# A change to a kernel

A Trainium2 kernel in raw Bass. Each change is traced through the code before it is run; then its result is given, and at the end why.

## The inputs

The reference program's inputs, by name, type and shape:

~~~text
L0_attn_resid_pre: float32 [8, 512, 256]
L0_attn_Wq: float32 [2048, 256]
L0_attn_Wk: float32 [2048, 256]
L0_attn_Wv: float32 [2048, 256]
L0_attn_Wo: float32 [256, 2048]
L0_ffn_weight: float32 [256, 256]
L0_ffn_scale: float32 [256]
L1_attn_Wq: float32 [256, 256]
L1_attn_Wk: float32 [256, 256]
L1_attn_Wv: float32 [256, 256]
L1_attn_Wo: float32 [256, 256]
L1_attn_rms_w: float32 [256]
L1_ffn_router_weight: float32 [8, 256]
L1_ffn_gate_up_proj: float32 [8, 352, 256]
L1_ffn_down_proj: float32 [8, 256, 176]
L1_ffn_sh_gate_w: float32 [704, 256]
L1_ffn_sh_up_w: float32 [704, 256]
L1_ffn_sh_down_w: float32 [256, 704]
L1_ffn_shared_gate_w: float32 [1, 256]
~~~

## The kernel

This version passes the check below. Parts that the changes do not touch are left out, as marked.

~~~python
from contextlib import ExitStack
import numpy as np
import concourse.bass as bass
from concourse import mybir
F32 = mybir.dt.float32
F32R = mybir.dt.float32r
ALU = mybir.AluOpType
ACT = mybir.ActivationFunctionType
AX = mybir.AxisListType
P = 128
D = 256
KC = D // P
S = 512
T = S // P
H0 = 16
DH = 128
PAIRS = H0 // 2
CLIP = 1024.0
MASKED = 1e30
BIG = 3e38
PASSES = ((1, 0), (0, 1), (0, 0))
HI, LO = 0, 1
class Space:
    def __init__(self, nc, stack, prefix):
        self.nc, self.stack, self.prefix = nc, stack, prefix
    def sb(self, name, shape, dt=F32):
        return self.stack.enter_context(self.nc.sbuf_tensor(self.prefix + name, shape, dt))
    def ps(self, name, shape, dt=F32):
        return self.stack.enter_context(self.nc.psum_tensor(self.prefix + name, shape, dt))
    def sem(self, name):
        return self.stack.enter_context(self.nc.semaphore(self.prefix + name))
def softmax_attention(nc, x_tokens, x_t, w_heads, slopes, y_scratch):
    batches = x_tokens.shape[0] - 1
    with ExitStack() as stack:
        m = Space(nc, stack, "attention_")
        w_qk = m.sb("w_qk", [P, H0 * 2 * 2 * KC * DH], F32R)
        w_v = [m.sb(f"w_v_{x}", [P, KC, H0 * DH], F32R) for x in ("hi", "lo")]
        w_o = [m.sb(f"w_o_{x}", [P, H0 * D], F32R) for x in ("hi", "lo")]
        split_weights(nc, w_heads, w_qk, w_v, w_o)
        attend(nc, m, batches, x_tokens, x_t, slopes, y_scratch, w_qk, w_v, w_o)
def split_weights(nc, w_heads, w_qk, w_v, w_o):
    SLOTS = 4
    QK, V, O = 2 * KC * DH, KC * DH, D
    with ExitStack() as stack:
        m = Space(nc, stack, "attention_split_")
        raw = [m.sb(f"raw_{i}", [P, QK + V + O]) for i in range(SLOTS)]
        loaded = [m.sem(f"raw_loaded_{i}") for i in range(SLOTS)]
        high_done = m.sem("w_high_done")
        low_done = m.sem("w_low_done")
        block = stack.enter_context(nc.Block())
        def parts(h, part):
            yield w_qk[:, (2 * h + part) * QK:(2 * h + part + 1) * QK], 0, QK
            yield w_v[part][:, :, h * DH:(h + 1) * DH], QK, V
            yield w_o[part][:, h * O:(h + 1) * O], QK + V, O
        def piece(i, at, n):
            r = raw[i][:, at:at + n]
            return r.rearrange("p (c n) -> p c n", c=KC) if n == V and at == QK else r
        @block.sync
        def _(sp):
            for h in range(H0):
                if h >= SLOTS:
                    sp.wait_ge(low_done, h - SLOTS + 1)
                sp.dma_start(raw[h % SLOTS][:], w_heads[h]).then_inc(loaded[h % SLOTS], 16)
        @block.scalar
        def _(act):
            for h in range(H0):
                act.wait_ge(loaded[h % SLOTS], 16 * (h // SLOTS + 1))
                for n, (dst, at, size) in enumerate(parts(h, HI)):
                    last = act.activation(dst, piece(h % SLOTS, at, size), ACT.Copy)
                last.then_inc(high_done, 1)
        @block.vector
        def _(dve):
            for h in range(H0):
                dve.wait_ge(high_done, h + 1)
                for (dst, at, size), (high, _, _) in zip(parts(h, LO), parts(h, HI)):
                    last = dve.tensor_tensor(dst, piece(h % SLOTS, at, size), high.bitcast(F32), ALU.subtract)
                last.then_inc(low_done, 1)
def attend(nc, m, batches, x_tokens, x_t, slopes, y_scratch, w_qk, w_v, w_o):
    QK = 2 * KC * DH
    stage = [m.sb(f"w_stage_{s}", [P, 2, 2, KC, DH], F32R) for s in "ab"]
    xt_raw = m.sb("xt_raw", [P, KC, S])
    xt = [m.sb(f"xt_{x}", [P, KC, S], F32R) for x in ("hi", "lo")]
    y = m.sb("y_tokens", [P, T, D])
    q = [[m.sb(f"q_{s}_{x}", [P, S], F32R) for x in ("hi", "lo")] for s in "ab"]
    k = [[m.sb(f"k_{s}_{x}", [P, S], F32R) for x in ("hi", "lo")] for s in "ab"]
    v = [m.sb(f"v_{x}", [P, T, 2 * DH], F32R) for x in ("hi", "lo")]
    z = [m.sb(f"z_{x}", [P, S], F32R) for x in ("hi", "lo")]
    pt = [m.sb(f"probs_t_{x}", [P, T, S], F32R) for x in ("hi", "lo")]
    WIDTH = [(t + 1) * P for t in range(T)]
    AT = [sum(WIDTH[:t]) for t in range(T)]
    probs = m.sb("probs", [P, sum(WIDTH)])
    distance = m.sb("distance", [P, S])
    bias = [m.sb(f"bias_{s}", [P, S]) for s in "ab"]
    slope = m.sb("slope", [P, H0])
    ident = m.sb("ident", [P, P])
    count = bias[0][:].bitcast(mybir.dt.int32)
    zeros = m.sb("zeros", [P, 2], F32R)
    low = m.sb("lowest", [P, 2 * T])
    total = m.sb("total", [P, 2 * T])
    inverse = m.sb("inverse", [P, 2 * T])
    scores = [m.ps(f"scores_{i}", [P, S]) for i in range(2)]
    turned = [m.ps(f"turned_{i}", [P, S]) for i in range(2)]
    proj = [m.ps(f"proj_{i}", [P, S]) for i in range(2)]
    out = [m.ps(f"out_{i}", [P, 2, D]) for i in range(2)]
    consts = m.sem("consts")
    stage_in = [m.sem(f"stage_{s}_in") for s in "ab"]
    xt_in, x_in = m.sem("xt_in"), m.sem("x_in")
    xt_high, xt_split = m.sem("xt_high"), m.sem("xt_split")
    proj_ready, proj_high, proj_low = m.sem("proj_ready"), m.sem("proj_high"), m.sem("proj_low")
    scores_ready, scores_clipped = m.sem("scores_ready"), m.sem("scores_clipped")
    biased, exp_done, inverse_done = m.sem("biased"), m.sem("exp_done"), m.sem("inverse_done")
    dve_passed, pool_passed = m.sem("dve_passed"), m.sem("pool_passed")
    bias_ready, probs_ready = m.sem("bias_ready"), m.sem("probs_ready")
    turned_ready, turned_high, turned_low = m.sem("turned_ready"), m.sem("turned_high"), m.sem("turned_low")
    out_ready, y_ready, y_stored = m.sem("out_ready"), m.sem("y_ready"), m.sem("y_stored")
    STEP = 8
    Q_B, K_B, V_0, V_1, Z_A, Q_A, K_A, Z_B = range(STEP)
    AHEAD = 2
    FREE = 2
    HEAD_UNIT = STEP // 2
    block = m.stack.enter_context(nc.Block())
    def numbers(eng, b, i):
        return eng.snap(b * (PAIRS * STEP) + i * STEP)
    @block.sync
    def _(sp):
        def weights(head):
            return w_qk[:, bass.ds(head * (2 * QK), 2 * QK)]
        def load_stage(slot, src):
            dst = stage[slot][:].rearrange("p a b c d -> p (a b c d)")
            sp.dma_start(dst.bitcast(F32), src.bitcast(F32)).then_inc(stage_in[slot], 16)
        def tokens(dram):
            return dram.rearrange("(t p) d -> p t d", p=P)
        sp.dma_start(xt_raw[:], x_t[0]).then_inc(xt_in, 16)
        load_stage(0, weights(0))
        load_stage(1, weights(1))
        sp.dma_start(slope[:], slopes).then_inc(consts, 16)
        sp.dma_start(y[:], tokens(x_tokens[0])).then_inc(x_in, 16)
        def step(n, next_a, next_b):
            sp.wait_ge(proj_ready, n + 2)
            load_stage(0, weights(next_a))
            sp.wait_ge(proj_ready, n + AHEAD + K_B + 1)
            load_stage(1, weights(next_b))
        with sp.Fori(0, batches) as b:
            sp.wait_ge(xt_split, b + 1)
            sp.dma_start(xt_raw[:], x_t[b + 1]).then_inc(xt_in, 16)
            with sp.Fori(0, PAIRS - 1) as i:
                step(numbers(sp, b, i), 2 * i + 2, 2 * i + 3)
            step(numbers(sp, b, PAIRS - 1), 0, 1)
            sp.wait_ge(y_ready, b + 1)
            sp.dma_start(tokens(y_scratch[b]), y[:]).then_inc(y_stored, 16)
            sp.wait_ge(y_stored, 16 * b + 16)
            sp.dma_start(y[:], tokens(x_tokens[b + 1])).then_inc(x_in, 16)
        sp.wait_ge(xt_in, 16 * (batches + 1))
        sp.wait_ge(x_in, 16 * (batches + 1))
        for s in range(2):
            sp.wait_ge(stage_in[s], 16 * (batches * PAIRS + 1))
    @block.gpsimd
    def _(pool):
        pool.memset(ident[:], 0.0).then_inc(consts, 1)
        pool.memset(zeros[:].bitcast(F32), 0.0).then_inc(consts, 1)
        pool.iota(count[:], pattern=[[-1, S]], base=S - P, channel_multiplier=0).then_inc(consts, 1)
        pool.wait_ge(consts, 16 + 3)
        pool.affine_select(ident[:], ident[:], compare_op=ALU.not_equal, fill=1.0, base=0,
                           pattern=[[-1, P]], channel_multiplier=1).then_inc(consts, 1)
        pool.tensor_copy(distance[:], count[:]).then_inc(consts, 1)
        pool.wait_ge(consts, 16 + 5)
        pool.affine_select(distance[:], distance[:], compare_op=ALU.is_ge, fill=MASKED, base=S - P,
                           pattern=[[-1, S]], channel_multiplier=1).then_inc(consts, 1)
        pool.wait_ge(consts, 16 + 6)
        def head_bias(slot, head):
            s = slope[:, bass.ds(head, 1)].broadcast_to([P, S])
            pool.tensor_tensor(bias[slot][:], distance[:], s, ALU.mult).then_inc(bias_ready, HEAD_UNIT)
        def normalise(tile, slot):
            for t in range(T):
                pool.wait_ge(inverse_done, tile + t + 1)
                pool.sem_inc(pool_passed, 1)
                p = probs[:, AT[t]:AT[t] + WIDTH[t]]
                pool.tensor_scalar(p, p, inverse[:, slot * T + t:slot * T + t + 1], 1.0,
                                   ALU.mult, ALU.mult).then_inc(probs_ready, 1)
        head_bias(0, 0)
        head_bias(1, 1)
        normalise(0, 0)
        def step(n, next_a, next_b):
            pool.wait_ge(biased, n + T)
            head_bias(0, next_a)
            normalise(n + T, 1)
            pool.wait_ge(biased, n + 2 * T)
            head_bias(1, next_b)
            normalise(n + 2 * T, 0)
        with pool.Fori(0, batches) as b:
            with pool.Fori(0, PAIRS - 1) as i:
                step(numbers(pool, b, i), 2 * i + 2, 2 * i + 3)
            step(numbers(pool, b, PAIRS - 1), 0, 1)
    @block.tensor
    def _(pe):
        def projection(unit, slot, which):
            for n, (a, b) in enumerate((p, c) for c in range(KC) for p in PASSES):
                last = pe.matmul(proj[unit % 2][:], stage[slot][:, a[0], which, b], xt[a[1]][:, b],
                                 start=(n == 0), stop=(n == 3 * KC - 1))
            last.then_inc(proj_ready, 1)
        def values(half, col):
            for t in range(2):
                at = (2 * half + t) * P
                for n, (a, c) in enumerate((p, c) for c in range(KC) for p in PASSES):
                    last = pe.matmul(proj[half][:, t * 2 * DH:(t + 1) * 2 * DH], xt[a[0]][:, c, at:at + P],
                                     w_v[a[1]][:, c, bass.ds(col, 2 * DH)],
                                     start=(n == 0), stop=(n == 3 * KC - 1))
            last.then_inc(proj_ready, 1)
        def score_tile(slot, t):
            for n, a in enumerate(PASSES):
                last = pe.matmul(scores[t % 2][:, 0:WIDTH[t]], q[slot][a[0]][:, t * P:(t + 1) * P],
                                 k[slot][a[1]][:, 0:WIDTH[t]], start=(n == 0), stop=(n == 2))
            last.then_inc(scores_ready, 1)
        def turn(tile, tiles=range(T)):
            for t in tiles:
                pe.wait_ge(probs_ready, tile + t + 1)
                pe.wait_ge(turned_low, tile + t - 1 + FREE)
                for c in range(t + 1):
                    last = pe.transpose(turned[t % 2][:, c * P:(c + 1) * P],
                                        probs[:, AT[t] + c * P:AT[t] + (c + 1) * P], ident[:])
                last.then_inc(turned_ready, 1)
        def attended(unit, slot):
            for c in range(T):
                for n, a in enumerate(PASSES):
                    last = pe.matmul(proj[unit % 2][:, c * P:S], v[a[0]][:, c, slot * DH:(slot + 1) * DH],
                                     pt[a[1]][:, c, c * P:S], start=(c == 0 and n == 0),
                                     stop=(c == T - 1 and n == 2))
            last.then_inc(proj_ready, 1)
        def project_out(col, tiles=range(T)):
            for t in tiles:
                for a in PASSES:
                    last = pe.matmul(out[t // 2][:, t % 2], z[a[0]][:, t * P:(t + 1) * P],
                                     w_o[a[1]][:, bass.ds(col, D)], start=False, stop=False,
                                     skip_group_check=True)
            return last
        def clear_out():
            for bank in out:
                pe.matmul(bank[:, 0, 0:2], w_qk[:, 0:P], zeros[:], start=True, stop=True,
                          skip_group_check=True)
        def free_bank(n, unit):
            pe.wait_ge(proj_low, n + AHEAD + unit - 1)
        pe.wait_ge(consts, 16 + 6)
        pe.wait_ge(xt_split, 1)
        pe.wait_ge(stage_in[0], 16)
        projection(0, 0, 0)
        projection(1, 0, 1)
        clear_out()
        pe.wait_ge(proj_low, 2)
        for t in range(T):
            if t >= 2:
                pe.wait_ge(scores_clipped, t - 1)
            score_tile(0, t)
        def step(b, n, i, last_pair):
            def scores_of(slot, tile, tiles):
                for t in tiles:
                    pe.wait_ge(scores_clipped, tile + t - 1)
                    score_tile(slot, t)
            pe.wait_ge(stage_in[1], 2 * n + 16)
            for unit, which in ((Q_B, 0), (K_B, 1)):
                free_bank(n, unit)
                projection(unit, 1, which)
            free_bank(n, V_0)
            values(0, i * (2 * DH))
            turn(n)
            free_bank(n, V_1)
            values(1, i * (2 * DH))
            pe.wait_ge(proj_low, n + AHEAD + K_B + 1)
            scores_of(1, n + T, (0, 1))
            free_bank(n, Z_A)
            pe.wait_ge(proj_low, n + AHEAD + V_1 + 1)
            pe.wait_ge(turned_low, n + T + FREE)
            attended(Z_A, 0)
            scores_of(1, n + T, (2, 3))
            pe.wait_ge(stage_in[0], 2 * n + 32)
            if last_pair:
                pe.wait_ge(xt_split, b + 2)
            for unit, which in ((Q_A, 0), (K_A, 1)):
                free_bank(n, unit)
                projection(unit, 0, which)
            turn(n + T, (0, 1))
            pe.wait_ge(proj_low, n + AHEAD + Z_A + 1)
            project_out(i * (2 * D), (0, 1))
            turn(n + T, (2, 3))
            project_out(i * (2 * D), (2, 3))
            pe.wait_ge(proj_low, n + AHEAD + K_A + 1)
            scores_of(0, n + 2 * T, (0, 1))
            free_bank(n, Z_B)
            pe.wait_ge(turned_low, n + 2 * T + FREE)
            attended(Z_B, 1)
            scores_of(0, n + 2 * T, (2, 3))
            pe.wait_ge(proj_low, n + AHEAD + Z_B + 1)
            last = project_out(i * (2 * D) + D)
            if last_pair:
                last.then_inc(out_ready, 1)
        with pe.Fori(0, batches) as b:
            with pe.Fori(0, PAIRS - 1) as i:
                step(b, numbers(pe, b, i), i, False)
            step(b, numbers(pe, b, PAIRS - 1), PAIRS - 1, True)
            pe.wait_ge(y_ready, b + 1)
            clear_out()
    NEGATIVE_SCALE = -1.0 / DH ** 0.5
    def unit_target(number, unit):
        bank = proj[number % 2][:]
        if unit in (V_0, V_1):
            t = 2 * (unit - V_0)
            return bank.rearrange("p (t n) -> p t n", t=2), [x[:, t:t + 2] for x in v], 1.0
        if unit in (Q_A, Q_B):
            return bank, [x[:] for x in q[unit == Q_B]], NEGATIVE_SCALE
        if unit in (K_A, K_B):
            return bank, [x[:] for x in k[unit == K_B]], 1.0
        return bank, [x[:] for x in z], 1.0
    @block.scalar
    def _(act):
        def split_x(b):
            act.wait_ge(xt_in, 16 * b + 16)
            act.activation(xt[HI][:], xt_raw[:], ACT.Copy).then_inc(xt_high, 1)
        def unit_high(number, unit, before=0):
            bank, dst, scale = unit_target(number, unit)
            act.wait_ge(proj_ready, before + number + 1)
            act.activation(dst[HI], bank, ACT.Copy, scale=scale).then_inc(proj_high, 1)
        def exponentials(tile, slot, t):
            act.wait_ge(biased, tile + t + 1)
            p = probs[:, AT[t]:AT[t] + WIDTH[t]]
            c = slot * T + t
            act.activation(p, p, ACT.Exp, bias=low[:, c:c + 1], scale=-1.0,
                           accum_out=total[:, c:c + 1]).then_inc(exp_done, 1)
        def turned_to_high(tile):
            for t in range(T):
                act.wait_ge(turned_ready, tile + t + 1)
                act.activation(pt[HI][:, 0:t + 1, t * P:(t + 1) * P],
                               turned[t % 2][:, 0:WIDTH[t]].rearrange("p (c n) -> p c n", c=t + 1),
                               ACT.Copy).then_inc(turned_high, 1)
        split_x(0)
        for number, unit in enumerate((Q_A, K_A)):
            unit_high(number, unit)
        for t in range(T):
            exponentials(0, 0, t)
        def step(b, n, last_pair):
            unit_high(AHEAD + Q_B, Q_B, n)
            unit_high(AHEAD + K_B, K_B, n)
            unit_high(AHEAD + V_0, V_0, n)
            turned_to_high(n)
            unit_high(AHEAD + V_1, V_1, n)
            if last_pair:
                split_x(b + 1)
            exponentials(n + T, 1, 0)
            exponentials(n + T, 1, 1)
            unit_high(AHEAD + Z_A, Z_A, n)
            exponentials(n + T, 1, 2)
            unit_high(AHEAD + Q_A, Q_A, n)
            exponentials(n + T, 1, 3)
            unit_high(AHEAD + K_A, K_A, n)
            turned_to_high(n + T)
            exponentials(n + 2 * T, 0, 0)
            exponentials(n + 2 * T, 0, 1)
            unit_high(AHEAD + Z_B, Z_B, n)
            exponentials(n + 2 * T, 0, 2)
            exponentials(n + 2 * T, 0, 3)
        with act.Fori(0, batches) as b:
            with act.Fori(0, PAIRS - 1) as i:
                step(b, numbers(act, b, i), False)
            step(b, numbers(act, b, PAIRS - 1), True)
    @block.vector
    def _(dve):
        def split_x(b):
            dve.wait_ge(xt_high, b + 1)
            dve.tensor_tensor(xt[LO][:], xt_raw[:], xt[HI][:].bitcast(F32), ALU.subtract).then_inc(xt_split, 1)
        def unit_low(number, unit, before=0):
            bank, dst, scale = unit_target(number, unit)
            dve.wait_ge(proj_high, before + number + 1)
            high = dst[HI].bitcast(F32)
            if scale == 1.0:
                dve.tensor_tensor(dst[LO], bank, high, ALU.subtract).then_inc(proj_low, 1)
            else:
                dve.scalar_tensor_tensor(dst[LO], bank, scale, high, ALU.mult, ALU.subtract).then_inc(proj_low, 1)
        def clip(tile, t, first=False):
            dve.wait_ge(scores_ready, tile + t + 1)
            if not first:
                dve.wait_ge(turned_ready, tile + t - T + 1)
            dve.tensor_scalar(probs[:, AT[t]:AT[t] + WIDTH[t]], scores[t % 2][:, 0:WIDTH[t]], CLIP, -CLIP,
                              ALU.min, ALU.max).then_inc(scores_clipped, 1)
        def add_bias(tile, slot, t, biases):
            if t == 0:
                dve.wait_ge(bias_ready, biases)
            dve.wait_ge(scores_clipped, tile + t + 1)
            dve.sem_inc(dve_passed, 1)
            p = probs[:, AT[t]:AT[t] + WIDTH[t]]
            c = slot * T + t
            dve.tensor_tensor_reduce(p, p, bias[slot][:, S - WIDTH[t]:S], 1.0, BIG, ALU.add, ALU.min,
                                     low[:, c:c + 1]).then_inc(biased, 1)
        def invert(tile, slot, t):
            dve.wait_ge(exp_done, tile + t + 1)
            c = slot * T + t
            dve.reciprocal(inverse[:, c:c + 1], total[:, c:c + 1]).then_inc(inverse_done, 1)
        def turned_to_low(tile):
            for t in range(T):
                dve.wait_ge(turned_high, tile + t + 1)
                dst = [x[:, 0:t + 1, t * P:(t + 1) * P] for x in pt]
                dve.tensor_tensor(dst[LO], turned[t % 2][:, 0:WIDTH[t]].rearrange("p (c n) -> p c n", c=t + 1),
                                  dst[HI].bitcast(F32), ALU.subtract).then_inc(turned_low, 1)
        def softmax(tile, slot, biases, between, first=False):
            clip(tile, 0, first)
            clip(tile, 1, first)
            add_bias(tile, slot, 0, biases)
            add_bias(tile, slot, 1, biases)
            invert(tile, slot, 0)
            invert(tile, slot, 1)
            between[0]()
            clip(tile, 2, first)
            clip(tile, 3, first)
            add_bias(tile, slot, 2, biases)
            add_bias(tile, slot, 3, biases)
            invert(tile, slot, 2)
            between[1]()
            invert(tile, slot, 3)
            between[2]()
        def nothing():
            pass
        dve.engine_nop().then_inc(turned_low, FREE)
        split_x(0)
        for number, unit in enumerate((Q_A, K_A)):
            unit_low(number, unit)
        softmax(0, 0, HEAD_UNIT, (nothing, nothing, nothing), first=True)
        def step(b, n, last_pair):
            unit_low(AHEAD + Q_B, Q_B, n)
            unit_low(AHEAD + K_B, K_B, n)
            unit_low(AHEAD + V_0, V_0, n)
            turned_to_low(n)
            unit_low(AHEAD + V_1, V_1, n)
            if last_pair:
                split_x(b + 1)
            softmax(n + T, 1, n + 2 * HEAD_UNIT, (lambda: unit_low(AHEAD + Z_A, Z_A, n),
                                                  lambda: unit_low(AHEAD + Q_A, Q_A, n),
                                                  lambda: unit_low(AHEAD + K_A, K_A, n)))
            turned_to_low(n + T)
            softmax(n + 2 * T, 0, n + 3 * HEAD_UNIT, (lambda: unit_low(AHEAD + Z_B, Z_B, n), nothing, nothing))
        with dve.Fori(0, batches) as b:
            with dve.Fori(0, PAIRS - 1) as i:
                step(b, numbers(dve, b, i), False)
            step(b, numbers(dve, b, PAIRS - 1), True)
            dve.wait_ge(x_in, 16 * b + 16)
            dve.wait_ge(out_ready, b + 1)
            for half in range(2):
                part = y[:, 2 * half:2 * half + 2]
                last = dve.tensor_tensor(part, out[half][:], part, ALU.add)
            last.then_inc(y_ready, 1)
H1 = 16
E1 = D // H1
PAD = 32
BLOCKS = H1 * PAD // P
PER_BLOCK = H1 // BLOCKS
LN_EPS, RMS_EPS, NORM_EPS = 1e-5, 1e-5, 1e-7
MAX_NORM = 0.99
EXPERTS = 8
I_MOE, I_SHARED = 176, 704
ROWS = P // EXPERTS
E_CHUNKS = I_MOE // ROWS
S_CHUNKS = -(-I_SHARED // P)
CHUNKS = E_CHUNKS + S_CHUNKS
SHARED = [c % 3 == 2 or c == CHUNKS - 1 for c in range(CHUNKS)]
assert sum(SHARED) == S_CHUNKS
ROUTER = 10
GU = 2 * KC * P
def block_one(nc, y_scratch, weights, tables, result):
    with ExitStack() as stack:
        m = Space(nc, stack, "block_one_")
        resident = dict(
            gate_up=[m.sb(f"gate_up_{x}", [P, CHUNKS, 2, KC, P], F32R) for x in ("hi", "lo")],
            down=[m.sb(f"down_{x}", [P, CHUNKS, D], F32R) for x in ("hi", "lo")],
            qkv=[m.sb(f"qkv_{x}", [P, KC, 3 * D], F32R) for x in ("hi", "lo")],
            router=[m.sb(f"router_{x}", [P, KC, ROUTER], F32R) for x in ("hi", "lo")],
        )
        split_block_one(nc, weights, resident)
        block_one_layers(nc, m, y_scratch, weights, tables, resident, result)
def split_block_one(nc, weights, resident):
    SLOTS = 4
    pieces = []
    for c in range(CHUNKS):
        pieces.append((weights["gate_up"][c], *[x[:, c] for x in resident["gate_up"]]))
        pieces.append((weights["down"][c], *[x[:, c] for x in resident["down"]]))
    for c in range(KC):
        pieces.append((weights["qkv"][:, c], *[x[:, c] for x in resident["qkv"]]))
    pieces.append((weights["router"], *[x[:] for x in resident["router"]]))
    with ExitStack() as stack:
        m = Space(nc, stack, "block_one_split_")
        raw = [m.sb(f"raw_{i}", [P, 3 * D]) for i in range(SLOTS)]
        loaded = [m.sem(f"raw_loaded_{i}") for i in range(SLOTS)]
        high_done, low_done = m.sem("w_high_done"), m.sem("w_low_done")
        block = stack.enter_context(nc.Block())
        def flat(ap):
            names = "abcd"[:len(ap.shape) - 1]
            return ap if len(names) == 1 else ap.rearrange(f"p {' '.join(names)} -> p ({' '.join(names)})")
        @block.sync
        def _(sp):
            for n, (src, high, _) in enumerate(pieces):
                if n >= SLOTS:
                    sp.wait_ge(low_done, n - SLOTS + 1)
                src, size = flat(src), flat(high).shape[1]
                sp.dma_start(raw[n % SLOTS][:, 0:size], src).then_inc(loaded[n % SLOTS], 16)
        @block.scalar
        def _(act):
            for n, (_, high, _) in enumerate(pieces):
                high = flat(high)
                act.wait_ge(loaded[n % SLOTS], 16 * (n // SLOTS + 1))
                act.activation(high, raw[n % SLOTS][:, 0:high.shape[1]], ACT.Copy).then_inc(high_done, 1)
        @block.vector
        def _(dve):
            for n, (_, high, low) in enumerate(pieces):
                high, low = flat(high), flat(low)
                dve.wait_ge(high_done, n + 1)
                dve.tensor_tensor(low, raw[n % SLOTS][:, 0:high.shape[1]], high.bitcast(F32),
                                  ALU.subtract).then_inc(low_done, 1)
def block_one_layers(nc, m, y_scratch, weights, tables, resident, result):
    batches = result.shape[0]
    gate_up, down, qkv, router = (resident[x] for x in ("gate_up", "down", "qkv", "router"))
    ffn_w = m.sb("ffn_w", [P, KC, D])
    ffn_scale = m.sb("ffn_scale", [P, D])
    wo = m.sb("wo", [P, KC, D])
    rms_w = m.sb("rms_w", [P, KC])
    cos, sin = m.sb("cos", [P, T, E1]), m.sb("sin", [P, T, E1])
    decay = m.sb("decay", [P, PER_BLOCK, BLOCKS * P])
    q_decay, k_decay = m.sb("q_decay", [P, H1]), m.sb("k_decay", [P, H1])
    own_head = m.sb("own_head", [P, PER_BLOCK * E1])
    chunk_decay = m.sb("chunk_decay", [P, BLOCKS, PER_BLOCK * E1])
    spread = m.sb("spread", [P, 2, P])
    ident = m.sb("ident", [P, P])
    descending = m.sb("descending", [P, T, EXPERTS])
    power = m.sb("power", [P, 2, T])
    x1 = m.sb("x1", [P, T, D])
    x2 = m.sb("x2", [P, T, D])
    x3 = m.sb("x3", [P, T, D])
    masked = m.sb("masked_scores", [P, PER_BLOCK, BLOCKS * P])
    x1t = masked[:, 0:KC]
    total = masked[:, KC:].rearrange("p a (b d) -> p (a b) d", d=D)
    x2_squares = total
    x2t = [m.sb(f"x2t_{x}", [P, KC, S], F32R) for x in ("hi", "lo")]
    x3t = [m.sb(f"x3t_{x}", [P, KC, S], F32R) for x in ("hi", "lo")]
    qk = m.sb("qk", [P, 2 * H1, E1])
    swapped = m.sb("swapped", [P, 2 * H1, E1])
    qk_pad = m.sb("qk_pad", [P, 2 * H1, PAD])
    kd_pad = m.sb("kd_pad", [P, H1, PAD])
    v = m.sb("v", [P, D])
    qt, kt = m.sb("qt", [P, BLOCKS * P]), m.sb("kt", [P, BLOCKS * P])
    state = m.sb("state", [P, BLOCKS, PER_BLOCK * E1])
    faded = m.sb("faded", [P, BLOCKS, PER_BLOCK * E1])
    update = m.sb("update", [P, BLOCKS, PER_BLOCK * E1])
    attn = m.sb("attn", [P, D])
    attn_t = m.sb("attn_t", [P, KC, P])
    junk = m.sb("junk", [P, D])
    stats, moments = m.sb("stats", [P, T, 6]), m.sb("moments", [P, T, 2])
    variance, inverse = m.sb("variance", [P, T]), m.sb("inverse", [P, T])
    squares = m.sb("squares", [P, T])
    norm = m.sb("norm", [P, 8, T])
    attn_squares, attn_inverse = m.sb("attn_squares", [P, T]), m.sb("attn_inverse", [P, T])
    logits = m.sb("logits", [P, T, ROUTER])
    pick = m.sb("pick", [P, 5, T, EXPERTS])
    best = m.sb("best", [P, 8, T])
    mix = m.sb("mix", [P, T, EXPERTS + 1])
    mix_t = m.sb("mix_t", [EXPERTS + 1, S])
    share = [m.sb(f"share_{x}", [P, S]) for x in ("experts", "shared")]
    SLOTS = 2
    hidden = [m.sb(f"hidden_{i}", [P, S]) for i in range(SLOTS)]
    hidden_split = [[m.sb(f"hidden_{x}_{i}", [P, S], F32R) for x in ("hi", "lo")] for i in range(SLOTS)]
    BANKS = 4
    bank = [m.ps(f"bank_{i}", [P, 512]) for i in range(BANKS)]
    gate_bank, up_bank = m.ps("gate_bank", [P, S]), m.ps("up_bank", [P, S])
    out = [m.ps(f"out_{i}", [P, 2, D]) for i in range(2)]
    loaded, consts = m.sem("loaded"), m.sem("consts")
    bank_ready = [m.sem(f"bank_{i}_ready") for i in range(BANKS)]
    bank_taken = [m.sem(f"bank_{i}_taken") for i in range(BANKS)]
    gate_ready, gate_taken = m.sem("gate_ready"), m.sem("gate_taken")
    up_ready, up_taken = m.sem("up_ready"), m.sem("up_taken")
    y_in, result_out = m.sem("y_in"), m.sem("result_out")
    stats_done, inverse_done = m.sem("stats_done"), m.sem("inverse_done")
    x1_done, x2_done, x3_done = m.sem("x1_done"), m.sem("x2_done"), m.sem("x3_done")
    turned_x1 = m.sem("turned_x1")
    x2t_high, x2t_split, x3t_high, x3t_split = (m.sem(x) for x in ("x2t_high", "x2t_split", "x3t_high", "x3t_split"))
    scaled, squares_done, norms_done, norm_floored, tanh_done = (
        m.sem(x) for x in ("scaled", "squares_done", "norms_done", "norm_floored", "tanh_done"))
    qk_copied, v_copied, swapped_done, rotated, kd_done = (
        m.sem(x) for x in ("qk_copied", "v_copied", "swapped_done", "rotated", "kd_done"))
    qt_done, kt_done, masked_done = m.sem("qt_done"), m.sem("kt_done"), m.sem("masked_done")
    state_ready, state_faded, update_done = m.sem("state_ready"), m.sem("state_faded"), m.sem("update_done")
    attn_done, attn_squared, attn_inverse_done, attn_t_done = (
        m.sem(x) for x in ("attn_done", "attn_squared", "attn_inverse_done", "attn_t_done"))
    gap_done, exp_done, mix_done, mix_t_done, share_done = (
        m.sem(x) for x in ("gap_done", "exp_done", "mix_done", "mix_t_done", "share_done"))
    tanh_gate, product_done, weighted, hidden_high, hidden_low = (
        m.sem(x) for x in ("tanh_gate", "product_done", "weighted", "hidden_high", "hidden_low"))
    x3_kept = m.sem("x3_kept")
    down_done, moe_done, result_ready = m.sem("down_done"), m.sem("moe_done"), m.sem("result_ready")
    front_chain, back_chain = m.sem("front_chain"), m.sem("back_chain")
    pool_chain, final_chain = m.sem("pool_chain"), m.sem("final_chain")
    final_stats, final_inverse = m.sem("final_stats"), m.sem("final_inverse")
    dve_passed, pool_passed = m.sem("dve_passed"), m.sem("pool_passed")
    X1T, FFN, X2T = 0, 2, 4
    TILE = 6
    QK_, V_, QT, KT, SCORES, MIXED, UPDATE, ATTN_T, OUT = 0, 1, 2, 3, 4, 8, 9, 10, 11
    PER_TILE = 12
    X3T = TILE + T * PER_TILE
    USES = X3T + KC
    PER_BANK = USES // BANKS
    RESULT_FREE = 17
    assert USES % BANKS == 0
    def at(t, use):
        return TILE + t * PER_TILE + use
    def bank_of(use):
        return bank[use % BANKS]
    def wait_bank(eng, b, use):
        eng.wait_ge(bank_ready[use % BANKS], b * PER_BANK + (use // BANKS + 1))
    def wait_free(eng, b, use):
        eng.wait_ge(bank_taken[use % BANKS], b * PER_BANK + (use // BANKS + 1))
    GATE_LOGITS, GATE_SHARE, UP_MIX, UP_SHARE = 0, 2, 1, 2
    MOE_USES = CHUNKS + 2
    def gate_use(c):
        return c + 2 if c else 1
    def up_use(c):
        return c + 2 if c else 0
    AHEAD_OF = [1, 6, 2, 8] + T * [0, 2, 2, 1, 2, 1]
    ROUTING_STEPS = 5
    EXPERT_STEPS = ROUTING_STEPS + 3 * (CHUNKS - 1) + 1
    def interleave(layers, experts):
        for n in AHEAD_OF:
            for _ in range(n):
                next(experts)
            next(layers)
        for _ in range(EXPERT_STEPS - 1 - sum(AHEAD_OF)):
            next(experts)
        for part in (layers, experts):
            for _ in part:
                pass
    def alone(part):
        for _ in part:
            pass
# ... lines 635 to 640 left out
    LOADED = 16 * len(loads)
# ... lines 642 to 644 left out
        def tokens(dram):
            return dram.rearrange("(t p) d -> p t d", p=P)
# ... lines 647 to 649 left out
        def store(b):
            sp.wait_ge(result_ready, b + 1)
            sp.dma_start(tokens(result[b]), total[:]).then_inc(result_out, 16)
# ... lines 653 to 659 left out
    def _(pool):
# ... lines 661 to 664 left out
        def root(dst, src, which):
            return pool.tensor_tensor(dst, src, power[:, which, 0:dst.shape[1]], ALU.pow)
        def layer_inverse(stats_sem, count, chain, chain_value, signal):
            pool.wait_ge(stats_sem, count)
            pool.sem_inc(pool_passed, 1)
            pool.tensor_scalar(variance[:], moments[:, :, 1], LN_EPS, 1.0, ALU.add, ALU.mult)\
                .then_inc(chain, 1)
            pool.wait_ge(chain, chain_value)
            root(inverse[:], variance[:], 0).then_inc(signal, 1)
        CHAIN = 3 + T
        def layers(b):
# ... lines 676 to 683 left out
            for t in range(T):
# ... lines 685 to 707 left out
                if t < T - 1:
                    pool.tensor_tensor(state[:], faded[:], update[:], ALU.add).then_inc(state_ready, 1)
                else:
                    pool.sem_inc(pool_passed, 1)
                    pool.memset(state[:], 0.0).then_inc(state_ready, 1)
# ... lines 713 to 716 left out
        def experts(b):
            for _ in range(ROUTING_STEPS - 1):
                yield
            pool.wait_ge(share_done, 2 * b + 2)
            weight(b, 0)
            yield
            for c in range(1, CHUNKS):
                yield
                weight(b, c)
                yield
                yield
            layer_inverse(final_stats, b + 1, final_chain, b + 1, final_inverse)
        def weight(b, c):
            pool.wait_ge(product_done, CHUNKS * b + c + 1)
            h = hidden[c % SLOTS][:]
            pool.tensor_tensor(h, h, share[SHARED[c]][:], ALU.mult).then_inc(weighted, 1)
# ... lines 733 to 737 left out
    def _(pe):
        def transposes(b, use, src, col):
            wait_free(pe, b, use)
            for t in range(T):
                last = pe.transpose(bank_of(use)[:, t * P:(t + 1) * P], src[:, t, col:col + P], ident[:])
            last.then_inc(bank_ready[use % BANKS], 1)
        def layers(b):
# ... lines 745 to 764 left out
            for t in range(T):
# ... lines 766 to 805 left out
                W = PER_BLOCK * E1
# ... lines 807 to 835 left out
        def experts(b):
            def free(taken, use):
                pe.wait_ge(taken, MOE_USES * b + use + 1)
            def expand(c, which, target, use, taken, ready):
                free(taken, use)
                for n, (p, k) in enumerate((p, k) for k in range(KC) for p in PASSES):
                    last = pe.matmul(target[:], gate_up[p[0]][:, c, which, k], x3t[p[1]][:, k],
                                     start=(n == 0), stop=(n == 3 * KC - 1))
                last.then_inc(ready, 1)
            def gate(c):
                expand(c, 0, gate_bank, gate_use(c), gate_taken, gate_ready)
            def up(c):
                expand(c, 1, up_bank, up_use(c), up_taken, up_ready)
            def contract(c):
                pe.wait_ge(hidden_low, CHUNKS * b + c + 1)
                for t in range(T):
                    for n, p in enumerate(PASSES):
                        last = pe.matmul(out[t // 2][:, t % 2], hidden_split[c % SLOTS][p[0]][:, t * P:(t + 1) * P],
                                         down[p[1]][:, c], start=(c == 0 and n == 0 and t % 2 == 0),
                                         stop=(c == CHUNKS - 1 and n == 2), skip_group_check=True)
                last.then_inc(down_done, 1)
            pe.wait_ge(x3t_split, 2 * b + 2)
# ... lines 858 to 941 left out
            def tanh(c):
                act.wait_ge(gate_ready, MOE_USES * b + gate_use(c) + 1)
                act.activation(hidden[c % SLOTS][:], gate_bank[:], ACT.Tanh, scale=0.5).then_inc(tanh_gate, 1)
            def high(c):
                act.wait_ge(weighted, CHUNKS * b + c + 1)
                act.activation(hidden_split[c % SLOTS][HI][:], hidden[c % SLOTS][:], ACT.Copy)\
                    .then_inc(hidden_high, 1)
# ... lines 949 to 976 left out
    def _(dve):
# ... lines 978 to 984 left out
        FRONT_LINKS, BACK_LINKS = 30, 58
        class Chain:
            def __init__(self, sem, base, links):
                self.sem, self.base, self.n, self.links = sem, base, 0, links
            def link(self, instruction):
                instruction.then_inc(self.sem, 1)
                self.n += 1
                dve.wait_ge(self.sem, self.base + self.n)
            def close(self):
                assert self.n == self.links, self.n
        def statistics(chain, src, signal):
            for t in range(T):
                last = dve.bn_stats(stats[:, t], src[:, t])
            chain.link(last)
            dve.sem_inc(dve_passed, 1)
            for t in range(T):
                last = dve.bn_aggr(moments[:, t], stats[:, t])
            last.then_inc(signal, 1)
        def normalise(src, dst, signal):
            for t in range(T):
                last = dve.tensor_scalar(dst[:, t], src[:, t], moments[:, t, 0:1], inverse[:, t:t + 1],
                                         ALU.subtract, ALU.mult)
            last.then_inc(signal, 1)
# ... lines 1008 to 1127 left out
            def wide(x):
                return x[:, :, None].broadcast_to([P, T, EXPERTS])
# ... lines 1130 to 1151 left out
            def activated(c):
                h = hidden[c % SLOTS][:]
                dve.wait_ge(tanh_gate, CHUNKS * b + c + 1)
                link(dve.scalar_tensor_tensor(h, h, 1.0, gate_bank[:], ALU.add, ALU.mult))
                dve.sem_inc(gate_taken, 1)
            def product(c):
                h = hidden[c % SLOTS][:]
                dve.wait_ge(up_ready, MOE_USES * b + up_use(c) + 1)
                link(dve.tensor_tensor(h, up_bank[:], h, ALU.mult))
                dve.sem_inc(up_taken, 1)
                dve.sem_inc(product_done, 1)
            def low(c):
                dve.wait_ge(hidden_high, CHUNKS * b + c + 1)
                dve.tensor_tensor(hidden_split[c % SLOTS][LO][:], hidden[c % SLOTS][:],
                                  hidden_split[c % SLOTS][HI][:].bitcast(F32), ALU.subtract).then_inc(hidden_low, 1)
# ... lines 1167 to 1206 left out
def two_block_kernel(nc, x_tokens, x_t, w_heads, slopes, *rest):
    result = rest[-1]
    weights = dict(zip(WEIGHTS, rest))
    tables = dict(zip(TABLES, rest[len(WEIGHTS):]))
    batches = result.shape[0]
    y_scratch = nc.dram_tensor("y_scratch", (batches, S, D), F32, kind="Internal").ap()
    softmax_attention(nc, x_tokens, x_t, w_heads, slopes, y_scratch)
    block_one(nc, y_scratch, weights, tables, result)
WEIGHTS = ("gate_up", "down", "qkv", "router", "ffn_w", "ffn_scale", "wo", "rms_w")
TABLES = ("cos", "sin", "decay", "q_decay", "k_decay", "own_head", "chunk_decay", "spread", "ident",
          "descending", "power")
def alibi_slopes(heads):
    return [2.0 ** (-8.0 * (h + 1) / heads) for h in range(heads)]
def shape_tables():
# ... lines 1221 to 1227 left out
    sin = np.concatenate([np.sin(theta), -np.sin(theta)], axis=1)
    def tiles(a):
        return a.reshape(T, P, -1).transpose(1, 0, 2)
    i = np.arange(P, dtype=f32)
# ... lines 1232 to 1242 left out
    tables = dict(
        cos=tiles(cos), sin=tiles(sin), decay=decay,
        q_decay=r[None, :] ** (i[:, None] + 1), k_decay=r[None, :] ** (P - 1 - i[:, None]),
        own_head=own, chunk_decay=own[:, None, :] * np.repeat(block_r, E1, axis=1)[None],
# ... lines 1247 to 1250 left out
def by_row(a):
    return a.reshape(KC, P, -1).transpose(1, 0, 2)
def pack_attention(Wq, Wk, Wv, Wo):
    qkv = [w.reshape(H0, DH, KC, P).transpose(0, 3, 2, 1).reshape(H0, P, KC * DH) for w in (Wq, Wk, Wv)]
    return np.concatenate(qkv + [Wo.reshape(D, H0, DH).transpose(1, 2, 0)], axis=2)
def pack_experts(gate_up_proj, down_proj, sh_gate_w, sh_up_w, sh_down_w):
    def chunks(experts, shared):
        n = shared.shape[1]
        e = experts.reshape(EXPERTS, E_CHUNKS, ROWS, n).transpose(1, 0, 2, 3).reshape(E_CHUNKS, P, n)
        s = np.zeros((S_CHUNKS * P, n), shared.dtype)
        s[:I_SHARED] = shared
        s = iter(s.reshape(S_CHUNKS, P, n))
        e = iter(e)
        return np.stack([next(s if x else e) for x in SHARED])
    gate = chunks(gate_up_proj[:, :I_MOE], sh_gate_w)
    up = chunks(gate_up_proj[:, I_MOE:], sh_up_w)
    both = np.stack([gate, up], axis=1).reshape(CHUNKS, 2, P, KC, P)
    return both.transpose(0, 4, 1, 3, 2), chunks(down_proj.transpose(0, 2, 1), sh_down_w.T)
def kernel(**inputs):
# ... lines 1270 to 1295 left out
    args = [nc.dram_tensor(n, v.shape, F32, kind="ExternalInput").ap() for n, v in arrays.items()]
    result = nc.dram_tensor("out_result", (batches, S, D), F32, kind="ExternalOutput").ap()
# ... lines 1298 to 1301 left out
~~~

## The check

Each version is built for the chip and then run in the instruction-level simulator with its race detector on. The run must end, and the outputs must be finite and agree with the reference within bounds. A version can fail by a data race, a semaphore race, a deadlock, NaN or inf, wrong values, a read of memory that it has not written, or a refusal by the build. The simulator fills memory that was never written with NaN and refuses most reads of bytes that still belong to an earlier tile.

## Change 1, to the kernel above

~~~diff
--- before.py
+++ after.py
@@ -219,8 +219,10 @@
                     last = pe.transpose(turned[t % 2][:, c * P:(c + 1) * P],
                                         probs[:, AT[t] + c * P:AT[t] + (c + 1) * P], ident[:])
                 last.then_inc(turned_ready, 1)
-        def attended(unit, slot):
+        def attended(unit, slot, number):
             for c in range(T):
+                if unit == Z_A and c % 2 == 0:
+                    pe.wait_ge(proj_low, number + AHEAD + (V_0 if c == 0 else V_1) + 1)
                 for n, a in enumerate(PASSES):
                     last = pe.matmul(proj[unit % 2][:, c * P:S], v[a[0]][:, c, slot * DH:(slot + 1) * DH],
                                      pt[a[1]][:, c, c * P:S], start=(c == 0 and n == 0),
@@ -250,6 +252,7 @@
             if t >= 2:
                 pe.wait_ge(scores_clipped, t - 1)
             score_tile(0, t)
+        turn(0, (0, 1))
         def step(b, n, i, last_pair):
             def scores_of(slot, tile, tiles):
                 for t in tiles:
@@ -259,25 +262,25 @@
             for unit, which in ((Q_B, 0), (K_B, 1)):
                 free_bank(n, unit)
                 projection(unit, 1, which)
+            turn(n, (2,))
             free_bank(n, V_0)
             values(0, i * (2 * DH))
-            turn(n)
+            turn(n, (3,))
             free_bank(n, V_1)
             values(1, i * (2 * DH))
             pe.wait_ge(proj_low, n + AHEAD + K_B + 1)
             scores_of(1, n + T, (0, 1))
             free_bank(n, Z_A)
-            pe.wait_ge(proj_low, n + AHEAD + V_1 + 1)
             pe.wait_ge(turned_low, n + T + FREE)
-            attended(Z_A, 0)
+            attended(Z_A, 0, n)
             scores_of(1, n + T, (2, 3))
+            turn(n + T, (0, 1))
             pe.wait_ge(stage_in[0], 2 * n + 32)
             if last_pair:
                 pe.wait_ge(xt_split, b + 2)
             for unit, which in ((Q_A, 0), (K_A, 1)):
                 free_bank(n, unit)
                 projection(unit, 0, which)
-            turn(n + T, (0, 1))
             pe.wait_ge(proj_low, n + AHEAD + Z_A + 1)
             project_out(i * (2 * D), (0, 1))
             turn(n + T, (2, 3))
@@ -286,8 +289,9 @@
             scores_of(0, n + 2 * T, (0, 1))
             free_bank(n, Z_B)
             pe.wait_ge(turned_low, n + 2 * T + FREE)
-            attended(Z_B, 1)
+            attended(Z_B, 1, n)
             scores_of(0, n + 2 * T, (2, 3))
+            turn(n + 2 * T, (0, 1))
             pe.wait_ge(proj_low, n + AHEAD + Z_B + 1)
             last = project_out(i * (2 * D) + D)
             if last_pair:
@@ -324,8 +328,8 @@
             c = slot * T + t
             act.activation(p, p, ACT.Exp, bias=low[:, c:c + 1], scale=-1.0,
                            accum_out=total[:, c:c + 1]).then_inc(exp_done, 1)
-        def turned_to_high(tile):
-            for t in range(T):
+        def turned_to_high(tile, tiles):
+            for t in tiles:
                 act.wait_ge(turned_ready, tile + t + 1)
                 act.activation(pt[HI][:, 0:t + 1, t * P:(t + 1) * P],
                                turned[t % 2][:, 0:WIDTH[t]].rearrange("p (c n) -> p c n", c=t + 1),
@@ -333,27 +337,33 @@
         split_x(0)
         for number, unit in enumerate((Q_A, K_A)):
             unit_high(number, unit)
-        for t in range(T):
-            exponentials(0, 0, t)
+        exponentials(0, 0, 0)
+        exponentials(0, 0, 1)
+        turned_to_high(0, (0, 1))
+        exponentials(0, 0, 2)
+        exponentials(0, 0, 3)
         def step(b, n, last_pair):
             unit_high(AHEAD + Q_B, Q_B, n)
             unit_high(AHEAD + K_B, K_B, n)
+            turned_to_high(n, (2,))
             unit_high(AHEAD + V_0, V_0, n)
-            turned_to_high(n)
+            turned_to_high(n, (3,))
             unit_high(AHEAD + V_1, V_1, n)
             if last_pair:
                 split_x(b + 1)
             exponentials(n + T, 1, 0)
             exponentials(n + T, 1, 1)
             unit_high(AHEAD + Z_A, Z_A, n)
+            turned_to_high(n + T, (0, 1))
             exponentials(n + T, 1, 2)
             unit_high(AHEAD + Q_A, Q_A, n)
             exponentials(n + T, 1, 3)
             unit_high(AHEAD + K_A, K_A, n)
-            turned_to_high(n + T)
+            turned_to_high(n + T, (2, 3))
             exponentials(n + 2 * T, 0, 0)
             exponentials(n + 2 * T, 0, 1)
             unit_high(AHEAD + Z_B, Z_B, n)
+            turned_to_high(n + 2 * T, (0, 1))
             exponentials(n + 2 * T, 0, 2)
             exponentials(n + 2 * T, 0, 3)
         with act.Fori(0, batches) as b:
@@ -392,8 +402,8 @@
             dve.wait_ge(exp_done, tile + t + 1)
             c = slot * T + t
             dve.reciprocal(inverse[:, c:c + 1], total[:, c:c + 1]).then_inc(inverse_done, 1)
-        def turned_to_low(tile):
-            for t in range(T):
+        def turned_to_low(tile, tiles):
+            for t in tiles:
                 dve.wait_ge(turned_high, tile + t + 1)
                 dst = [x[:, 0:t + 1, t * P:(t + 1) * P] for x in pt]
                 dve.tensor_tensor(dst[LO], turned[t % 2][:, 0:WIDTH[t]].rearrange("p (c n) -> p c n", c=t + 1),
@@ -408,6 +418,7 @@
             between[0]()
             clip(tile, 2, first)
             clip(tile, 3, first)
+            turned_to_low(tile, (0, 1))
             add_bias(tile, slot, 2, biases)
             add_bias(tile, slot, 3, biases)
             invert(tile, slot, 2)
@@ -424,15 +435,16 @@
         def step(b, n, last_pair):
             unit_low(AHEAD + Q_B, Q_B, n)
             unit_low(AHEAD + K_B, K_B, n)
+            turned_to_low(n, (2,))
             unit_low(AHEAD + V_0, V_0, n)
-            turned_to_low(n)
+            turned_to_low(n, (3,))
             unit_low(AHEAD + V_1, V_1, n)
             if last_pair:
                 split_x(b + 1)
             softmax(n + T, 1, n + 2 * HEAD_UNIT, (lambda: unit_low(AHEAD + Z_A, Z_A, n),
                                                   lambda: unit_low(AHEAD + Q_A, Q_A, n),
                                                   lambda: unit_low(AHEAD + K_A, K_A, n)))
-            turned_to_low(n + T)
+            turned_to_low(n + T, (2, 3))
             softmax(n + 2 * T, 0, n + 3 * HEAD_UNIT, (lambda: unit_low(AHEAD + Z_B, Z_B, n), nothing, nothing))
         with dve.Fori(0, batches) as b:
             with dve.Fori(0, PAIRS - 1) as i:
~~~

### Trace

1. The diff by hunk, without judgement.
 - `attended` gains `number`; for `Z_A` it waits on `proj_low` at c=0 and c=2. It touches `v` and the proj banks.
 - PE preamble gains `turn(0, (0, 1))`.
 - PE step: `turn(n)` becomes `turn(n, (2,))` before V_0 and `turn(n, (3,))` after it. The V_1 wait before `attended` goes. `turn(n + T, (0, 1))` moves ahead of the `stage_in[0]` wait.
 - PE tail: `turn(n + 2 * T, (0, 1))` follows the last scores.
 - ACT and DVE: `turned_to_high` and `turned_to_low` take a tile list. Calls split into (0,1), (2,), (3,) or (2,3). On DVE the (0,1) part sits in `softmax` after `clip(tile, 3, first)`.
 - Shared objects: `turned[0..1]`, `probs`, `pt`, and the `turned_ready/high/low` and `probs_ready` counts. No allocation changes.

2. Does every tile get turned exactly once and in count order on all three engines?
 - PE: preamble tiles 0,1. Step n=0 gives 2, 3, then 4,5 (n+T), 6,7, then 8,9 (n+2T). Step n=8 gives 10, 11, 12 and so on.
 - ACT: preamble (0,1), step (2), (3), (4,5), (6,7), (8,9). The same order.
 - DVE: `softmax(0, ...)` gives 0,1; the step gives 2, 3; `softmax(n + T)` gives 4,5; then (6,7); `softmax(n + 2 * T)` gives 8,9. The same order.
 - `n` comes from b*64 + i*8, so the last pair of batch b (i=7) ends with tiles 64(b+1) and 64(b+1)+1, which are the next batch's first two. The counts chain across batches. Each semaphore is still incremented by one engine only.

3. Is a `turned` bank reused too early? `pe.wait_ge(turned_low, tile + t - 1 + FREE)` with the initial `then_inc(turned_low, FREE)` of 2. Tile 0 wants 1 and tile 1 wants 2, both met by the nop. Tile 2 wants 3, which is tile 0's low part done; tile 3 wants 4, tile 1 done. For n=8, tile 12 wants 13, tile 10 done. The wait always names the previous user of that bank. Within a bank, ACT reads after `turned_ready` and DVE after `turned_high`, so ACT and DVE do not meet there either. The Trainium skill's PSUM page makes even read-with-read of one bank by two engines an error; the two semaphores serialise it.

4. Can the preamble hang? PE issues scores 0, 1, then 2 after `scores_clipped` 1 and 3 after 2; these are DVE's first two clips. Then `turn(0, (0, 1))` wants `probs_ready` 1 and 2. DVE runs clip 0,1, add_bias 0,1, invert 0,1, needing of ACT only exponentials 0,1, which precede ACT's `turned_to_high(0, (0, 1))`. Pool's `normalise(0, 0)` issues t=0,1 on `inverse_done` 1,2. DVE then clips 2,3, whose scores PE issued before the turn, and waits on `turned_high`. ACT supplies it, then exponentials 2,3 follow DVE's add_bias 2,3. No cycle.

5. Can the slot-B half hang? PE: scores (0,1), `attended(Z_A)`, scores (2,3), turn (0,1), Q_A, K_A.
 - ACT: exp 0, 1, Z_A high, turned 0,1, exp 2, Q_A, exp 3, K_A, turned 2,3.
 - DVE: clip 0,1, add 0,1, invert 0,1, Z_A low, clip 2,3, turned 0,1, add 2,3, invert 2, Q_A, invert 3, K_A, turned 2,3.
 - PE's turn needs `probs_ready` n+5, n+6, which come from inverts before Z_A. Clips 2,3 need scores issued before the turn, plus `turned_ready` n+3 and n+4, issued earlier in the step. ACT's exp 2 waits on add_bias 2, which waits on turned 0,1, already behind ACT. Invert 2 waits on exp 2, and Q_A low on Q_A high, which PE issued after the turn. The chain is acyclic.
 - Pool gets past `biased` at n+T through the previous softmax, as its order is unaltered.

6. The slot-A half: PE scores (0,1), Z_B, scores (2,3), turn n+8,n+9, then project_out. ACT and DVE put turned 0,1 after Z_B in matching order. On the last pair this turn precedes `out_ready`; DVE reaches `dve.wait_ge(out_ready, b + 1)` only after the whole softmax, which needs nothing PE issues later. In the next step, turn (2,) needs `probs_ready` n+3, from invert 2 in the softmax already issued. PE's free_bank(V_0) wants proj_low n+3, which is Q_B and so precedes DVE's turned 2. PE's turn (2,) precedes V_0, and ACT and DVE also take turned 2 before V_0. It closes, and in the final batch the two surplus turns find their probs ready, since Pool normalises all four.

7. Is `pt` overwritten while `attended` still reads it? Tiles (0,1) of the next head now go into `pt` much earlier. ACT's `turned_to_high(n + T, (0, 1))` follows `unit_high(AHEAD + Z_A, ...)`, whose `act.wait_ge(proj_ready, before + number + 1)` is met by the last attended matmul. The Trainium skill's TensorE page says matmuls complete in program order, so all `pt` reads are over. The n+2T case follows Z_B the same way. DVE's low half waits on `turned_high` after that. ACT overwriting `pt[HI]` against DVE's older read of it is closed by PE's `turned_low` wait ahead of `attended`, which precedes that `proj_ready`.

8. Does `attended` see a complete `pt`? `pe.wait_ge(turned_low, n + T + FREE)` needs n+4 tiles, all of head n; for Z_B it is n+8. The surplus tiles n+4,n+5 cannot be counted in their place, since DVE takes tiles in order. Tiles 0,1 written in the earlier half persist: nobody else writes `pt` between.

9. Is the split V wait enough? V_0 fills `v[:, 0:2]`, V_1 fills `v[:, 2:4]`. c=0 waits proj_low n+2+2+1 = n+5 (preamble 2, Q_B, K_B, V_0), c=2 waits n+6, which includes V_1. So c=0,1 read V_0's tiles and c=2,3 read V_1's. ACT's high part precedes DVE's low part through `proj_high`. Z_A writes bank 0 while V_1 is drained from bank 1, and `free_bank(n, Z_A)` also demands n+5, so V_0 has left bank 0. V_1 high in the next step waits on PE's V_1, behind `attended(Z_B)`.

10. `probs`: clip of tile+t waits `turned_ready` of tile+t-T, i.e. the transposes that read that region are complete. With the earlier turns this wait is only met sooner. DVE's added instruction between clip and `add_bias` leaves `dve.wait_ge(scores_clipped, tile + t + 1)` in place for the same-engine read. Moving `turn(n + T, (0, 1))` ahead of the stage and `xt_split` waits removes none of them. `turned_to_low` is defined above `softmax`; every call has the new argument, and every `attended` call passes `n`.

11. Weighing: no fault is found in order, counts, banks or readiness. The riskiest access is the early write of `pt` tiles 0,1 for the next head, closed by `act.wait_ge(proj_ready, before + number + 1)` in the Z_A or Z_B evacuation. The forecast is a pass.

Verdict before the run: it passes the check (chance of passing: 92 in 100).

### Result

The version passed the check.

## Why change 1 passed

A near version deadlocked:

~~~text
DeadlockException: Deadlock detected!
simulate(): machine quiescent with 35 timeline(s) still parked — deadlock:
  core 0 I-1055: parked on SemWait { wait: SyncWait { sync_type: semaphore, id: 113, ant_name: Some("attention_proj_ready"), wait_mode: sem_ge_reg, wait_value: None, wait_reg: Some("Activation_tmp_1052") }, receive_overhead_ns: 8 }
  core 0 I-1282: parked on SemWait { wait: SyncWait { sync_type: semaphore, id: 114, ant_name: Some("attention_proj_high"), wait_mode: sem_ge_reg, wait_value: None, wait_reg: Some("DVE_tmp_1279") }, receive_overhead_ns: 7 }
[cut]
~~~

From that version to this one:

~~~diff
--- before.py
+++ after.py
@@ -220,8 +220,8 @@
                                         probs[:, AT[t] + c * P:AT[t] + (c + 1) * P], ident[:])
                 last.then_inc(turned_ready, 1)
-        def attended(unit, slot, n):
+        def attended(unit, slot, number):
             for c in range(T):
                 if unit == Z_A and c % 2 == 0:
-                    pe.wait_ge(proj_low, n + AHEAD + (V_0 if c == 0 else V_1) + 1)
+                    pe.wait_ge(proj_low, number + AHEAD + (V_0 if c == 0 else V_1) + 1)
                 for n, a in enumerate(PASSES):
                     last = pe.matmul(proj[unit % 2][:, c * P:S], v[a[0]][:, c, slot * DH:(slot + 1) * DH],
~~~

The place most easily broken is the split wait inside `attended`. Its body holds `for n, a in enumerate(PASSES)`, a loop that rebinds `n` and leaves it at 2. The passing version takes the step base as `number`, which no loop touches, so the wait at c=2 is `number + AHEAD + V_1 + 1`, that is number+6: V_1's low half.

The near version named that parameter `n`. At c=0 the value was right, but at c=2 it became 2 + 2 + 3 + 1 = 8, whatever the step. In the first step (base 0) the order on `proj_low` is Q_B 3, K_B 4, V_0 5, V_1 6, Z_A 7, Q_A 8. PE would wait for Q_A's low half in the middle of issuing Z_A, before `last.then_inc(proj_ready, 1)`. ACT then waits on `attention_proj_ready` for Z_A, and DVE on `attention_proj_high`, as I-1055 and I-1282 show. The printed part omits the PE entry and the register values, so naming Z_A as the unit is likely.

In later steps (not run), 8 would already be met and would no longer guard V_1.

The deciding rule comes from the code: Python loop variables rebind the function's parameter.

The trace in hindsight. The forecast was right. Step 9 decided the split V wait: its n+5 at c=0 and n+6 at c=2 recount correctly. It did not remark that `attended` contains an inner `for n`, which the separate name `number` keeps harmless; that is the hazard the near run exposed. Step 11 instead ranked the early `pt` write highest, and its closing line holds. The pass agrees with the order arguments of steps 4 to 6 in the simulator, and settles nothing about the chip. No step rested on left-out lines.

To carry over. When a wait moves into an unrolled Python loop and takes a counter base as a parameter, check that no inner loop rebinds that name before a later trip computes its wait value.
